# A change to a kernel

A Trainium2 kernel in raw Bass. Each change is traced through the code before it is run; then its result is given, and at the end why.

## The inputs

From the reference program:

~~~python
kernel_name = 'mk_metaformer_d1_conv_nhwc512_r4_fe1062'
_drawn_inputs = setup_inputs
def setup_inputs(seed: int=0):
    np.random.seed(seed)
    _w = jnp.asarray
    def _rec_inputs():
        import jax
        import jax.numpy as jnp
        _gk = jax.random.key(seed)
        x = -0.000125 + 0.9999 * jax.random.normal(jax.random.fold_in(_gk, 1), (16, 16, 16, 128), jnp.float32)
        return x
    x = _rec_inputs()
    def _L0_conv_setup():
        import jax, jax.numpy as jnp
        import numpy as np
        B, H, W, C = (16, 16, 16, 128)
        DIM, VDIM = (64, 64)
        key = jax.random.key(seed)
        ks = jax.random.split(key, 5)
        s = 0.02
        return {'x': jax.random.normal(ks[0], (B, H, W, C), jnp.float32), 'Wq': jax.random.normal(ks[1], (C, DIM), jnp.float32) * s, 'bq': jnp.zeros((DIM,), jnp.float32), 'Wk': jax.random.normal(ks[2], (C, VDIM), jnp.float32) * s, 'bk': jnp.zeros((VDIM,), jnp.float32), 'Wv': jax.random.normal(ks[3], (C, VDIM), jnp.float32) * s, 'bv': jnp.zeros((VDIM,), jnp.float32), 'Wr': jax.random.normal(ks[4], (DIM, C), jnp.float32) * s, 'br': jnp.zeros((C,), jnp.float32)}
    _L0_conv_all = _L0_conv_setup()
    _L0_conv_in = {k: v for k, v in _L0_conv_all.items() if k in ('Wq', 'bq', 'Wk', 'bk', 'Wv', 'bv', 'Wr', 'br')}
    del _L0_conv_all
    def _L0_ffn_setup():
        import jax, jax.numpy as jnp
        import numpy as np
        NUM_EXPERTS = 8
        TOP_K = 2
        key = jax.random.key(seed)
        ks = jax.random.split(key, 6)
        B, S, D, F, E = (2, 512, 128, 384, NUM_EXPERTS)
        scale = 0.02
        return {'x': jax.random.normal(ks[0], (B, S, D), dtype=jnp.float32), 'Wg': jax.random.normal(ks[1], (D, E), dtype=jnp.float32) * scale, 'W1': jax.random.normal(ks[2], (E, D, F), dtype=jnp.float32) * scale, 'W2': jax.random.normal(ks[3], (E, F, D), dtype=jnp.float32) * scale, 'W3': jax.random.normal(ks[4], (E, D, F), dtype=jnp.float32) * scale, 'b3': jax.random.normal(ks[5], (E, F), dtype=jnp.float32) * scale}
    _L0_ffn_all = _L0_ffn_setup()
    _L0_ffn_in = {k: v for k, v in _L0_ffn_all.items() if k in ('Wg', 'W1', 'W2', 'W3', 'b3')}
    del _L0_ffn_all
    return {'x': x, 'L0_conv_Wq': _L0_conv_in['Wq'], 'L0_conv_bq': _L0_conv_in['bq'], 'L0_conv_Wk': _L0_conv_in['Wk'], 'L0_conv_bk': _L0_conv_in['bk'], 'L0_conv_Wv': _L0_conv_in['Wv'], 'L0_conv_bv': _L0_conv_in['bv'], 'L0_conv_Wr': _L0_conv_in['Wr'], 'L0_conv_br': _L0_conv_in['br'], 'L0_ffn_Wg': _L0_ffn_in['Wg'], 'L0_ffn_W1': _L0_ffn_in['W1'], 'L0_ffn_W2': _L0_ffn_in['W2'], 'L0_ffn_W3': _L0_ffn_in['W3'], 'L0_ffn_b3': _L0_ffn_in['b3']}
def setup_inputs(seed=0):
    import zlib
    import numpy as np
    out = dict(_drawn_inputs(seed))
    spreads = {'L0_conv_bq': (0.0, 0.8),
     'L0_conv_bk': (0.0, 0.8),
     'L0_conv_bv': (0.0, 0.8),
     'L0_conv_br': (0.0, 0.1)}
    factors = {'L0_conv_Wq': 8.0,
     'L0_conv_Wk': 8.0,
     'L0_conv_Wv': 8.0,
     'L0_conv_Wr': 8.0,
     'L0_ffn_Wg': 8.0,
     'L0_ffn_W1': 7.884,
     'L0_ffn_W2': 7.832,
     'L0_ffn_W3': 7.863,
     'L0_ffn_b3': 8.0}
    for name, (base, spread) in spreads.items():
        noise = np.random.default_rng([zlib.crc32(name.encode()), seed]).standard_normal(out[name].shape)
        drawn = base * np.exp(spread * noise) if base else spread * noise
        out[name] = jnp.asarray(drawn.astype(out[name].dtype))
    for name, factor in factors.items():
        out[name] = (out[name] * factor).astype(out[name].dtype)
    return out
~~~

## The kernel

This version passes the check below. Parts that the changes do not touch are left out, as marked.

~~~python
from contextlib import ExitStack
import concourse.bass as bass
from concourse import mybir
F32 = mybir.dt.float32
F32R = mybir.dt.float32r
BF16 = mybir.dt.bfloat16
I32 = mybir.dt.int32
U32 = mybir.dt.uint32
ALU = mybir.AluOpType
ACT = mybir.ActivationFunctionType
AX = mybir.AxisListType
P = 128
LN_C_EPS = 1e-6
LN_T_EPS = 1e-5
def ds(start, size):
    return slice(start, start + size) if isinstance(start, int) else bass.ds(start, size)
class Step:
    def __init__(self, pair, offset):
        self.pair, self.offset = pair, offset
        self.par = offset % 2
        self.half = pair + offset // 2
        self.n = pair * 2 + offset
    def shift(self, k):
        return Step(self.pair, self.offset + k)
class Slot:
    def __init__(self, rnd, offset, ring, tiles):
        self.rnd, self.offset, self.size, self.tiles = rnd, offset, ring, tiles
        self.n = rnd * ring + offset
        self.par = offset % 2
        self.ring = offset % ring
        self.round = rnd + offset // ring
    def shift(self, k):
        return Slot(self.rnd, self.offset + k, self.size, self.tiles)
    def has(self, k):
        return not isinstance(self.n, int) or 0 <= self.n + k < self.tiles
def build(nc, x, Wq, bq, Wk, bk, Wv, bv, Wr, br, Wg, W1, W2, W3, b3, out):
    B, H, W, C = x.shape
    TOK = B * H * W
    NT = TOK // P
    DIM = Wq.shape[1]
    VDIM = Wk.shape[1]
    E, _, F = W1.shape
    TPU = 4
    NU = NT // TPU
    IMG = H * W
    K = 2
    KF = F // P
    REGION = TOK + P
    NS = (K * TOK + E * (P - 1)) // P
    SPARE = NS - K * TOK // P
    ROW = P + 2
    RING = 10
    DEST, WEIGHT = P, P + 1
# ... lines 54 to 56 left out
    sorted_rows = nc.dram_tensor("sorted_rows", [E * REGION + SPARE * P, ROW], F32)
    result_rows = nc.dram_tensor("result_rows", [K * TOK + (E + SPARE) * P, P], F32)
    with ExitStack() as ctx:
        def sb(name, shape, dt=F32):
            return ctx.enter_context(nc.sbuf_tensor(name, shape, dt))
        def sem(name):
            return ctx.enter_context(nc.semaphore(name))
        bank = [ctx.enter_context(nc.psum_tensor(f"bank{i}", [P, 512], F32)) for i in range(8)]
        ident = sb("ident", [P, P])
        earlier = sb("earlier", [P, P], BF16)
# ... lines 67 to 79 left out
        bq_col = sb("bq_col", [DIM, 1])
        wr = sb("wr", [DIM, C])
        br_all = sb("br_all", [P, C])
        wq_t = sb("wq_t", [DIM, C])
        wqr = sb("wqr", [P, C])
        bq_wide = sb("bq_wide", [DIM, P])
        bqr = sb("bqr", [P, C])
        wg = sb("wg", [P, E])
        w_all = sb("w_all", [P, E, 3, F])
        w_hi = sb("w_hi", [P, E, 3, F], F32R)
        w_lo = sb("w_lo", [P, E, 3, F], F32R)
        b3_all = sb("b3_all", [P, E, F])
        x_all = sb("x_all", [P, NT, C])
        x1_all = x_all
        stats = sb("stats", [P, 2, TPU, 6])
        mean_var = sb("mean_var", [P, 2, TPU, 2])
        var_eps = sb("var_eps", [P, 2, TPU])
        power = sb("power", [P, 2, TPU])
        rstd = sb("rstd", [P, 2, TPU])
        shift = sb("shift", [P, 2, TPU])
        xn = [sb(f"xn{i}", [P, TPU, C]) for i in range(2)]
        xn_t = sb("xn_t", [P, TPU * P])
# ... lines 102 to 137 left out
        slot_expert = sb("slot_expert", [1, NS], I32)
        xs = [sb(f"xs{i}", [P, ROW]) for i in range(RING)]
        xs_hi = [sb(f"xs_hi{i}", [P, P], F32R) for i in range(2)]
        xs_lo = [sb(f"xs_lo{i}", [P, P], F32R) for i in range(2)]
        silu_h = [sb(f"silu_h{i}", [P, F]) for i in range(2)]
        gate = [sb(f"gate{i}", [P, F]) for i in range(2)]
        act_rows = [sb(f"act_rows{i}", [P, F]) for i in range(2)]
        act_hi = [sb(f"act_hi{i}", [P, F], F32R) for i in range(2)]
        act_lo = [sb(f"act_lo{i}", [P, F], F32R) for i in range(2)]
        w_flat = w_all[:].rearrange("p e j f -> p (e j f)")
        UC = TPU * C
        ys = [w_flat[:, 8 * UC + i * P:8 * UC + (i + 1) * P] for i in range(RING)]
        y0 = [w_flat[:, (0 + i) * UC:(1 + i) * UC] for i in range(2)]
        y1 = [w_flat[:, (2 + i) * UC:(3 + i) * UC] for i in range(2)]
        half_sum = [w_flat[:, (4 + i) * UC:(5 + i) * UC] for i in range(2)]
        res = [w_flat[:, (6 + i) * UC:(7 + i) * UC] for i in range(2)]
        pool_consts = sem("pool_consts")
        dve_consts = sem("dve_consts")
        small_in = sem("small_in")
        expert_in = sem("expert_in")
        w_hi_ready = sem("w_hi_ready")
        w_lo_ready = sem("w_lo_ready")
        wq_t_ps = sem("wq_t_ps")
# ... lines 161 to 204 left out
        waited_dve = sem("waited_dve")
        waited_pool = sem("waited_pool")
        waited_pe = sem("waited_pe")
        counts_ps = sem("counts_ps")
# ... lines 209 to 211 left out
        xs_in = [sem(f"xs_in{i}") for i in range(RING)]
        xst_ps = sem("xst_ps")
        xs_hi_ready = sem("xs_hi_ready")
        xs_lo_ready = sem("xs_lo_ready")
        h_ps = sem("h_ps")
        g_ps = sem("g_ps")
        silu_ready = sem("silu_ready")
        gate_ready = sem("gate_ready")
        act_ready = sem("act_ready")
        actt_ps = sem("actt_ps")
        act_hi_ready = sem("act_hi_ready")
        act_lo_ready = sem("act_lo_ready")
        y_ps = sem("y_ps")
        y_sb = sem("y_sb")
        y_out = [sem(f"y_out{i}") for i in range(RING)]
        y_in = [sem(f"y_in{i}") for i in range(2)]
        half_ready = sem("half_ready")
        res_ready = sem("res_ready")
        out_done = [sem(f"out_done{i}") for i in range(2)]
        POOL_CONSTS = 7
        EXPERT_LOADS = 16 * (3 + KF)
        SCATTERS = K * TPU
        block = ctx.enter_context(nc.Block())
        def at_least(eng, semaphore, value):
            if not (isinstance(value, int) and value <= 0):
                eng.wait_ge(semaphore, value)
        def wait_in_front(eng, own, *waits):
            for semaphore, value in waits:
                eng.wait_ge(semaphore, value)
            eng.sem_inc(own, 1)
        class units:
            @staticmethod
            def has(u):
                return not isinstance(u.n, int) or 0 <= u.n < NU
            @staticmethod
            def upto(n):
                return min(n, NU) if isinstance(n, int) else n
            @staticmethod
            def read(n):
                return [] if isinstance(n, int) and n <= 0 else [(rstd_ready, n), (shift_ready, n)]
        def run_units(eng, iteration):
            for i in range(-1, 2):
                iteration(Step(0, i))
            with eng.Fori(1, NU // 2 - 1) as q:
                iteration(Step(q, 0))
                iteration(Step(q, 1))
            for i in range(NU - 2, NU + 1):
                iteration(Step(0, i))
        def run_slots(eng, step, before=None):
            if before is not None:
                before(Slot(0, 0, RING, NS))
            rounds = (NS - 1) // RING
            for o in range(RING):
                step(Slot(0, o, RING, NS))
            with eng.Fori(1, rounds) as q:
                for o in range(RING):
                    step(Slot(q, o, RING, NS))
            for n in range(rounds * RING, NS + 2):
                step(Slot(0, n, RING, NS))
        @block.sync
        def _(sp):
            def load_x(u):
                at_least(sp, x_in[u.par], u.half * 16)
                sp.dma_start(x_all[:, ds(u.n * TPU, TPU), :].rearrange("p (b s) c -> p b (s c)", s=2),
                             x_tok[:, ds(u.n * 2, 2), :]).then_inc(x_in[u.par], 16)
            load_x(Step(0, 0))
            load_x(Step(0, 1))
            with sp.Fori(1, NU // 2) as q:
                load_x(Step(q, 0))
                load_x(Step(q, 1))
            sp.dma_start(w_all[:, :, 0, :], W1.rearrange("e c f -> c e f")).then_inc(expert_in, 16)
            sp.dma_start(w_all[:, :, 1, :], W3.rearrange("e c f -> c e f")).then_inc(expert_in, 16)
            for k in range(KF):
                sp.dma_start(w_all[:, :, 2, k * C:(k + 1) * C],
# ... lines 286 to 292 left out
            def free_rows(u):
                sp.wait_ge(scattered[u.par], u.half * (16 * SCATTERS) + 16 * SCATTERS)
                sp.sem_inc(rows_free, 1)
            sp.sem_inc(rows_free, 2)
# ... lines 297 to 300 left out
            for e in range(E):
                n_rows = sp.value_load(count_i[0:1, e:e + 1], min_val=0, max_val=TOK)
                sp.dma_start(sorted_rows[ds(n_rows + e * REGION, P), :], pad_rows[:, e, :]).then_inc(pads_in, 16)
            sp.wait_ge(pads_in, 16 * (E + SPARE))
            for i in range(2):
                sp.wait_ge(scattered[i], 16 * SCATTERS * (NU // 2))
            sp.wait_ge(table_ready, 1)
            def load_rows(q, b):
                s = q * RING + b
                at_least(sp, y_out[b], q * 16)
                first = sp.value_load(slot_row[0:1, ds(s, 1)], min_val=0, max_val=E * REGION + (SPARE - 1) * P)
                sp.dma_start(xs[b][:], sorted_rows[ds(first, P), :]).then_inc(xs_in[b], 16)
            for b in range(RING):
                load_rows(0, b)
# ... lines 315 to 319 left out
            for b in range(RING):
                sp.wait_ge(y_out[b], 16 * ((NS - b + RING - 1) // RING))
            def load_results(u):
                at_least(sp, res_ready, u.n - 1)
                for k, y in ((0, y0), (1, y1)):
                    src = result_rows[ds(u.n * TPU * P + k * TOK, TPU * P), :]
                    sp.dma_start(y[u.par][:].rearrange("p (b m) -> p b m", b=2),
                                 src.rearrange("(b p s) c -> p b (s c)", p=P, s=2)).then_inc(y_in[u.par], 16)
# ... lines 328 to 333 left out
        def _(pe):
            def weights_product():
                nc.tensor.transpose(bank[4][0:DIM, 0:P], wq[:], ident[:]).then_inc(wq_t_ps, 1)
                pe.wait_ge(wq_t_sb, 1)
                nc.tensor.matmul(bank[5][:, 0:C], wq_t[:], wr[:], start=True, stop=True).then_inc(wqr_ps, 1)
                pe.wait_ge(bq_wide_ready, 1)
                nc.tensor.matmul(bank[6][:, 0:C], bq_wide[:], wr[:], start=True, stop=True).then_inc(wqr_ps, 1)
            def transpose_xn(u):
                pe.wait_ge(xn_ready, u.n + 1)
                at_least(pe, xnt_sb, u.n)
                for t in range(TPU):
                    last = nc.tensor.transpose(bank[0][:, t * P:(t + 1) * P], xn[u.par][:, t, :], ident[:])
                last.then_inc(xnt_ps, 1)
            def project_kv(u):
                pe.wait_ge(xnt_sb, u.n + 1)
                at_least(pe, exp_done, u.n)
                nc.tensor.matmul(bank[1][:], wkv[:], xn_t[:], start=True, stop=True).then_inc(kv_ps, 1)
            def transpose_probs(u):
                wait_in_front(pe, waited_pe, (probs_ready, u.n + 1), *([(pk_sb, u.n)] if units.has(u.shift(-1)) else []))
                for t in range(TPU):
                    last = nc.tensor.transpose(bank[2][:, t * VDIM:(t + 1) * VDIM],
                                               probs[u.par][0:VDIM, t // 2, (t % 2) * P:(t % 2 + 1) * P],
                                               ident[0:VDIM, 0:VDIM])
                last.then_inc(pk_ps, 1)
            def weigh_tokens(u):
                pe.wait_ge(pk_sb, u.n + 1)
                at_least(pe, mix_sb, u.n)
                for m in range(2):
                    for s in range(2):
                        last = nc.tensor.matmul(bank[3][:, m * VDIM:(m + 1) * VDIM], xn[u.par][:, 2 * m + s, :],
                                                pk[:, 2 * m + s, :], start=(s == 0), stop=(s == 1))
                last.then_inc(xk_ps, 1)
            def mix_channels(u):
                pe.wait_ge(xk_sb, u.n + 1)
                at_least(pe, wqr_sb, 2)
                for m in range(2):
                    last = nc.tensor.matmul(bank[3][VDIM:P, P + m * C:P + (m + 1) * C],
                                            xk[:, m * VDIM:(m + 1) * VDIM], wqr[:], start=True, stop=True)
                last.then_inc(mix_ps, 1)
            def attend(u):
                pe.wait_ge(mix_sb, u.n + 1)
                at_least(pe, x1_ready, u.n)
                for t in range(TPU):
                    m, s = t // 2, t % 2
                    o = bank[4][:, t * C:(t + 1) * C]
                    last = nc.tensor.matmul(o, probs[u.par][VDIM:P, m, s * P:(s + 1) * P],
                                            mix[VDIM:P, m * C:(m + 1) * C], start=True, stop=True)
                last.then_inc(attn_ps, 1)
            def transpose_tn(u):
                pe.wait_ge(tn_ready, u.n + 1)
                at_least(pe, tnt_sb, u.n)
                for t in range(TPU):
                    last = nc.tensor.transpose(bank[5][:, t * P:(t + 1) * P], row_buf[u.par][:, t, 0, 0:C], ident[:])
                last.then_inc(tnt_ps, 1)
            def route(u):
                pe.wait_ge(tnt_sb, u.n + 1)
                at_least(pe, rows_ready, u.n)
                for t in range(TPU):
                    last = nc.tensor.matmul(bank[6][:, t * E:(t + 1) * E], tn_t[:, t * P:(t + 1) * P], wg[:],
                                            start=True, stop=True)
                last.then_inc(logits_ps, 1)
# ... lines 395 to 407 left out
            def iteration(i):
# ... lines 409 to 420 left out
                if units.has(old):
                    route(old)
                    rank(old)
            pe.wait_ge(small_in, 16 * 9)
            pe.wait_ge(pool_consts, POOL_CONSTS)
            weights_product()
            run_units(pe, iteration)
            pe.wait_ge(rows_ready, NU)
            nc.tensor.matmul(bank[7][:, 0:E], all_ones[:], seen[:], start=True, stop=True).then_inc(counts_ps, 1)
            pe.wait_ge(table_ready, 1)
            pe.wait_ge(w_lo_ready, E)
            def transpose_rows(s, b):
                pe.wait_ge(xs_in[b], 16 * s.round + 16)
                at_least(pe, xs_lo_ready, s.n)
                nc.tensor.transpose(bank[0][:, 0:P], xs[b][:, 0:P], ident[:]).then_inc(xst_ps, 1)
            def expert(w, e, j):
                return w[:, ds(e, 1), j, :].rearrange("p a f -> p (a f)")
            def up(s):
                e = pe.value_load(slot_expert[0:1, ds(s.n, 1)], min_val=0, max_val=E - 1)
                hi, lo = xs_hi[s.par][:], xs_lo[s.par][:]
                pe.wait_ge(xs_hi_ready, s.n + 1)
                at_least(pe, silu_ready, s.n - 1)
                at_least(pe, gate_ready, s.n - 1)
                for j in range(2):
                    o = bank[1 + 2 * j + s.par][:, 0:F]
                    nc.tensor.matmul(o, hi, expert(w_hi, e, j), start=True, stop=False)
                    nc.tensor.matmul(o, hi, expert(w_lo, e, j), start=False, stop=False)
                pe.wait_ge(xs_lo_ready, s.n + 1)
                for j in range(2):
                    o = bank[1 + 2 * j + s.par][:, 0:F]
                    nc.tensor.matmul(o, lo, expert(w_hi, e, j), start=False, stop=True).then_inc((h_ps, g_ps)[j], 1)
            def transpose_act(s):
                pe.wait_ge(act_ready, s.n + 1)
                at_least(pe, act_lo_ready, s.n - 1)
                for k in range(KF):
                    last = nc.tensor.transpose(bank[5 + s.par][:, k * P:(k + 1) * P],
                                               act_rows[s.par][:, k * P:(k + 1) * P], ident[:])
                last.then_inc(actt_ps, 1)
            def down(s):
                e = pe.value_load(slot_expert[0:1, ds(s.n, 1)], min_val=0, max_val=E - 1)
                pe.wait_ge(act_hi_ready, s.n + 1)
                at_least(pe, y_sb, s.n)
                terms = [(act_hi, w_hi), (act_hi, w_lo), (act_lo, w_hi)]
                for i, (a, w) in enumerate(terms):
                    if a is act_lo:
                        pe.wait_ge(act_lo_ready, s.n + 1)
                    for k in range(KF):
                        last = nc.tensor.matmul(bank[7][:, 0:C], a[s.par][:, k * P:(k + 1) * P],
                                                w[:, ds(e, 1), 2, k * C:(k + 1) * C].rearrange("p a c -> p (a c)"),
                                                start=(i == 0 and k == 0), stop=(i == 2 and k == KF - 1))
                last.then_inc(y_ps, 1)
            def step(s):
                if s.has(1):
                    transpose_rows(s.shift(1), s.shift(1).ring)
                if s.has(0):
                    up(s)
                if s.has(-1):
                    transpose_act(s.shift(-1))
                if s.has(-2):
                    down(s.shift(-2))
            run_slots(pe, step, lambda s: transpose_rows(s, 0))
        @block.scalar
        def _(act):
            for dst, src in ((wkv[:, 0:VDIM], Wk), (wkv[:, VDIM:P], Wv), (wq[:], Wq), (wr[:], Wr), (wg[:], Wg),
                             (bkv[0:VDIM, :], bk.unsqueeze(1)), (bkv[VDIM:P, :], bv.unsqueeze(1)),
                             (bq_col[:], bq.unsqueeze(1)), (br_all[:], br.partition_broadcast(P))):
                act.dma_start(dst, src).then_inc(small_in, 16)
            def copy_products():
                act.wait_ge(wq_t_ps, 1)
                nc.scalar.activation(wq_t[:], bank[4][0:DIM, 0:P], ACT.Copy).then_inc(wq_t_sb, 1)
                act.wait_ge(wqr_ps, 2)
                nc.scalar.activation(wqr[:], bank[5][:, 0:C], ACT.Copy).then_inc(wqr_sb, 1)
                nc.scalar.activation(bqr[:], bank[6][:, 0:C], ACT.Copy).then_inc(wqr_sb, 1)
            def normalise_x(u):
                act.wait_ge(shift_ready, u.n + 1)
                at_least(act, xk_ps, u.n - 1)
                for t in range(TPU):
                    last = nc.scalar.activation(xn[u.par][:, t, :],
                                                x_all[:, ds(u.n * TPU + t, 1), :].rearrange("p a c -> p (a c)"),
                                                ACT.Identity, bias=shift[:, 0, t:t + 1], scale=rstd[:, 0, t:t + 1])
                last.then_inc(xn_ready, 1)
            def copy_xnt(u):
                act.wait_ge(xnt_ps, u.n + 1)
                at_least(act, kv_ps, u.n)
                nc.scalar.activation(xn_t[:], bank[0][:], ACT.Copy).then_inc(xnt_sb, 1)
            def exp_kv(u):
                act.wait_ge(kv_bias, u.n + 1)
                at_least(act, probs_ready, u.n)
                for m in range(2):
                    last = nc.scalar.activation(exps[:, m, :], bank[1][:, m * IMG:(m + 1) * IMG], ACT.Exp,
                                                bias=exp_bias[:, m:m + 1], accum_out=exp_sum[:, m:m + 1])
                last.then_inc(exp_done, 1)
            def copy_pk(u):
                act.wait_ge(pk_ps, u.n + 1)
                at_least(act, xk_ps, u.n)
                nc.scalar.activation(pk[:], bank[2][:, 0:TPU * VDIM].rearrange("p (t v) -> p t v", t=TPU),
                                     ACT.Copy).then_inc(pk_sb, 1)
            def copy_xk(u):
                act.wait_ge(xk_ps, u.n + 1)
                at_least(act, mix_ps, u.n)
                nc.scalar.activation(xk[:], bank[3][:, 0:P], ACT.Copy).then_inc(xk_sb, 1)
            def normalise_t(u):
                act.wait_ge(shift_ready, u.n + 3)
                act.wait_ge(rows_free, u.n + 1)
                for t in range(TPU):
                    last = nc.scalar.activation(
                        row_buf[u.par][:, t, :, 0:C],
                        x1_all[:, ds(u.n * TPU + t, 1), :].broadcast_to([P, K, C]),
                        ACT.Identity, bias=shift[:, 1, t:t + 1], scale=rstd[:, 1, t:t + 1])
                last.then_inc(tn_ready, 1)
            def copy_tnt(u):
                act.wait_ge(tnt_ps, u.n + 1)
                at_least(act, logits_ps, u.n)
                nc.scalar.activation(tn_t[:], bank[5][:], ACT.Copy).then_inc(tnt_sb, 1)
            def round_weights(u):
                act.wait_ge(expert_in, EXPERT_LOADS)
                nc.scalar.activation(w_hi[:, ds(u.n, 1), :, :].rearrange("p a j f -> p (a j f)"),
                                     w_all[:, ds(u.n, 1), :, :].rearrange("p a j f -> p (a j f)"),
                                     ACT.Copy).then_inc(w_hi_ready, 1)
            def exp_gap(u):
                act.wait_ge(gap_ready, u.n + 1)
                nc.scalar.activation(gap_exp[:], gap[:], ACT.Exp).then_inc(gap_exp_ready, 1)
            def iteration(i):
                new, old = i.shift(1), i.shift(-1)
                if units.has(i):
                    copy_pk(i)
                    copy_xk(i)
# ... lines 548 to 555 left out
                if units.has(new):
                    exp_kv(new)
                if units.has(old):
                    exp_gap(old)
                    round_weights(old)
            copy_products()
            run_units(act, iteration)
            def copy_rows_t(s):
                act.wait_ge(xst_ps, s.n + 1)
                at_least(act, g_ps, s.n - 1)
                at_least(act, xs_lo_ready, s.n - 1)
                nc.scalar.activation(xs_hi[s.par][:], bank[0][:, 0:P], ACT.Copy).then_inc(xs_hi_ready, 1)
            def silu(s):
                act.wait_ge(h_ps, s.n + 1)
                at_least(act, act_ready, s.n - 1)
                nc.scalar.activation(silu_h[s.par][:], bank[1 + s.par][:, 0:F], ACT.Silu).then_inc(silu_ready, 1)
            def copy_act_t(s):
                act.wait_ge(actt_ps, s.n + 1)
                at_least(act, y_ps, s.n - 1)
                nc.scalar.activation(act_hi[s.par][:], bank[5 + s.par][:, 0:F], ACT.Copy).then_inc(act_hi_ready, 1)
            def scale_result(s):
                act.wait_ge(y_ps, s.n + 1)
                at_least(act, y_out[s.ring], s.round * 16)
                nc.scalar.activation(ys[s.ring][:], bank[7][:, 0:C], ACT.Copy,
                                     scale=xs[s.ring][:, WEIGHT:WEIGHT + 1]).then_inc(y_sb, 1)
            def step(s):
                if s.has(1):
                    copy_rows_t(s.shift(1))
                if s.has(-2):
                    copy_act_t(s.shift(-2))
                if s.has(0):
                    silu(s)
                if s.has(-2):
                    scale_result(s.shift(-2))
            run_slots(act, step, copy_rows_t)
            def store(u):
                act.wait_ge(res_ready, u.n + 1)
                act.dma_start(out_tok[:, ds(u.n * 2, 2), :],
                              res[u.par][:].rearrange("p (b m) -> p b m", b=2)).then_inc(out_done[u.par], 16)
# ... lines 595 to 600 left out
        def _(dve):
# ... lines 602 to 611 left out
            def after(ins, semaphore, value):
                ins.then_inc(semaphore, 1)
                dve.wait_ge(semaphore, value)
            def stats_of_x(u):
                wait_in_front(dve, waited_dve, (x_in[u.par], u.half * 16 + 16))
                for t in range(TPU):
                    last = nc.vector.bn_stats(stats[:, 0, t, :],
                                              x_all[:, ds(u.n * TPU + t, 1), :].rearrange("p a c -> p (a c)"))
                last.then_inc(bn_c_steps, 1)
                wait_in_front(dve, waited_dve, (bn_c_steps, u.n * 2 + 1), *units.read(u.n))
                for t in range(TPU):
                    last = nc.vector.bn_aggr(mean_var[:, 0, t, :], stats[:, 0, t, :])
                last.then_inc(bn_c_steps, 1)
# ... lines 625 to 634 left out
            def find_shift(m):
                dve.wait_ge(rstd_ready, m.n + 1)
                at_least(dve, xn_ready, units.upto(m.n))
                at_least(dve, tn_ready, m.n - 2)
                nc.vector.scalar_tensor_tensor(out=shift[:], in0=mean_var[:, :, :, 0], scalar=-1.0, in1=rstd[:],
                                               op0=ALU.mult, op1=ALU.mult).then_inc(shift_ready, 1)
            def add_br(u):
                dve.wait_ge(xn_ready, u.n + 1)
                nc.vector.tensor_tensor(x1_all[:, ds(u.n * TPU, TPU), :], x_all[:, ds(u.n * TPU, TPU), :],
                                        br_all[:].unsqueeze(1).broadcast_to([P, TPU, C]),
                                        ALU.add).then_inc(x_br_ready, 1)
            def add_mix_bias(u):
                dve.wait_ge(mix_ps, u.n + 1)
                at_least(dve, attn_ps, u.n)
                nc.vector.tensor_tensor(mix[VDIM:P, :].rearrange("p (m c) -> p m c", m=2),
                                        bank[3][VDIM:P, P:P + 2 * C].rearrange("p (m c) -> p m c", m=2),
                                        bqr[VDIM:P, :].unsqueeze(1).broadcast_to([VDIM, 2, C]),
                                        ALU.add).then_inc(mix_sb, 1)
            def max_kv(u):
                dve.wait_ge(kv_ps, u.n + 1)
                after(nc.vector.tensor_reduce(col_max[:], bank[1][:].rearrange("p (m n) -> p m n", m=2), AX.X,
                                              ALU.max), max_steps, u.n * 2 + 1)
                after(nc.vector.tensor_scalar(neg_max[:], col_max[:], bkv[:, 0:1], -1.0, ALU.add, ALU.mult),
                      max_steps, u.n * 2 + 2)
                nc.vector.tensor_scalar(exp_bias[:], neg_max[:], bkv[:, 0:1], None, ALU.add).then_inc(kv_bias, 1)
            def normalise_probs(u):
                dve.wait_ge(exp_done, u.n + 1)
                after(nc.vector.reciprocal(inv_sum[:], exp_sum[:]), sum_steps, u.n + 1)
                at_least(dve, attn_ps, u.n - 1)
                for m in range(2):
                    last = nc.vector.tensor_scalar(probs[u.par][:, m, :], exps[:, m, :], inv_sum[:, m:m + 1], None, ALU.mult)
                last.then_inc(probs_ready, 1)
            def add_x(u):
                dve.wait_ge(attn_ps, u.n + 1)
                dve.wait_ge(x_br_ready, u.n + 1)
                nc.vector.tensor_tensor(x1_all[:, ds(u.n * TPU, TPU), :],
                                        bank[4][:].rearrange("p (t c) -> p t c", t=TPU),
                                        x1_all[:, ds(u.n * TPU, TPU), :], ALU.add).then_inc(x1_ready, 1)
            def choose(u):
                wait_in_front(dve, waited_dve, (logits_ps, u.n + 1))
                for t in range(TPU):
                    last = nc.vector.max(top[:, t, :], bank[6][:, t * E:(t + 1) * E])
                after(last, pick_steps, u.n * 3 + 1)
                nc.vector.tensor_tensor(gap[:], top[:, :, 1], top[:, :, 0], ALU.subtract).then_inc(gap_ready, 1)
                for t in range(TPU):
                    last = nc.vector.max_index(top_idx[:, t, :], top[:, t, :], bank[6][:, t * E:(t + 1) * E])
                after(last, pick_steps, u.n * 3 + 2)
                after(nc.vector.tensor_tensor(
                    chosen[:], iota_e[:].unsqueeze(1).unsqueeze(1).broadcast_to([P, K, TPU, E]),
                    top_idx[:, :, 0:K].rearrange("p t k -> p k t").unsqueeze(3).broadcast_to([P, K, TPU, E]),
                    ALU.is_equal), pick_steps, u.n * 3 + 3)
                nc.vector.tensor_tensor(member[:], chosen[:, 0], chosen[:, 1], ALU.add).then_inc(member_ready, 1)
            def split_weights(u):
                dve.wait_ge(w_hi_ready, u.n + 1)
                nc.vector.tensor_tensor(w_lo[:, ds(u.n, 1), :, :].rearrange("p a j f -> p (a j f)"),
                                        w_all[:, ds(u.n, 1), :, :].rearrange("p a j f -> p (a j f)"),
                                        w_hi[:].bitcast(F32)[:, ds(u.n, 1), :, :].rearrange("p a j f -> p (a j f)"),
                                        ALU.subtract).then_inc(w_lo_ready, 1)
            def weigh_and_place(u):
                rows_i = row_buf[u.par][:].bitcast(I32)
                dve.wait_ge(rows_free, u.n + 1)
                nc.vector.tensor_copy(rows_i[:, :, :, DEST], dest_ids[:, ds(u.n * TPU, TPU), :])
                dve.wait_ge(gap_exp_ready, u.n + 1)
                after(nc.vector.tensor_scalar(gap_den[:], gap_exp[:], 1.0, None, ALU.add), weight_steps, u.n * 2 + 1)
                after(nc.vector.reciprocal(row_buf[u.par][:, :, 0, WEIGHT], gap_den[:]), weight_steps, u.n * 2 + 2)
                nc.vector.tensor_tensor(row_buf[u.par][:, :, 1, WEIGHT], gap_exp[:], row_buf[u.par][:, :, 0, WEIGHT],
                                        ALU.mult)
                dve.wait_ge(rank_ps, u.n + 1)
                after(nc.vector.tensor_tensor(place[:], bank[7][:, 0:TPU * E].rearrange("p (t e) -> p t e", e=E),
                                              region[:].unsqueeze(1).broadcast_to([P, TPU, E]), ALU.add),
                      place_steps, u.n * 3 + 1)
                after(nc.vector.tensor_tensor(place_of[:].rearrange("p (k t) e -> p k t e", k=K), chosen[:],
                                              place[:].unsqueeze(1).broadcast_to([P, K, TPU, E]), ALU.mult),
                      place_steps, u.n * 3 + 2)
                with nc.allow_low_precision("whole numbers below 2^24, and sums of up to four ones"):
                    nc.vector.tensor_reduce(position[u.par][:], place_of[:], AX.X, ALU.add)
                    after(nc.vector.tensor_reduce(member_sum[:], member[:].rearrange("p t e -> p e t"), AX.X, ALU.add),
                          place_steps, u.n * 3 + 3)
                nc.vector.tensor_tensor(seen[:], seen[:], member_sum[:], ALU.add).then_inc(rows_ready, 1)
            def iteration(i):
                new, old = i.shift(1), i.shift(-1)
# ... lines 716 to 739 left out
            def link(ins):
                chain[0] += 1
                after(ins, table_steps, chain[0])
# ... lines 743 to 762 left out
            nc.vector.scalar_tensor_tensor(out=slot_row[:], in0=slot_in[:], scalar=float(P), in1=slot_base[:],
                                           op0=ALU.mult, op1=ALU.add).then_inc(table_ready, 1)
            dve.wait_ge(table_ready, 1)
            dve.wait_ge(expert_in, EXPERT_LOADS)
            def gated(s):
                e = dve.value_load(slot_expert[0:1, ds(s.n, 1)], min_val=0, max_val=E - 1)
                dve.wait_ge(g_ps, s.n + 1)
                nc.vector.tensor_tensor(gate[s.par][:], bank[3 + s.par][:, 0:F],
                                        b3_all[:, ds(e, 1), :].rearrange("p a f -> p (a f)"),
                                        ALU.add).then_inc(gate_ready, 1)
                dve.wait_ge(gate_ready, s.n + 1)
                dve.wait_ge(silu_ready, s.n + 1)
                at_least(dve, actt_ps, s.n - 1)
                nc.vector.tensor_tensor(act_rows[s.par][:], silu_h[s.par][:], gate[s.par][:],
                                        ALU.mult).then_inc(act_ready, 1)
            def split_rows(s):
                dve.wait_ge(xs_hi_ready, s.n + 1)
                at_least(dve, g_ps, s.n - 1)
                nc.vector.tensor_tensor(xs_lo[s.par][:], bank[0][:, 0:P], xs_hi[s.par][:].bitcast(F32),
                                        ALU.subtract).then_inc(xs_lo_ready, 1)
            def split_act(s):
                dve.wait_ge(act_hi_ready, s.n + 1)
                at_least(dve, y_ps, s.n - 1)
                nc.vector.tensor_tensor(act_lo[s.par][:], bank[5 + s.par][:, 0:F], act_hi[s.par][:].bitcast(F32),
                                        ALU.subtract).then_inc(act_lo_ready, 1)
            def step(s):
                if s.has(1):
                    split_rows(s.shift(1))
                if s.has(-2):
                    split_act(s.shift(-2))
                if s.has(0):
                    gated(s)
            run_slots(dve, step, split_rows)
            def combine(u):
                dve.wait_ge(y_in[u.par], u.half * 32 + 32)
                nc.vector.tensor_tensor(half_sum[u.par][:], y0[u.par][:], y1[u.par][:], ALU.add).then_inc(half_ready, 1)
                dve.wait_ge(half_ready, u.n + 1)
                at_least(dve, out_done[u.par], u.half * 16)
                nc.vector.tensor_tensor(res[u.par][:], half_sum[u.par][:],
                                        x1_all[:, ds(u.n * TPU, TPU), :].rearrange("p t c -> p (t c)"),
                                        ALU.add).then_inc(res_ready, 1)
            combine(Step(0, 0))
            combine(Step(0, 1))
# ... lines 806 to 809 left out
        def _(pool):
            nc.gpsimd.memset(ident[:], 0.0)
            nc.gpsimd.memset(earlier[:], 1.0)
            nc.gpsimd.memset(pad_rows[:], 0.0).then_inc(pool_steps, 1)
            pool.wait_ge(pool_steps, 1)
            nc.gpsimd.affine_select(out=ident[:], in_=ident[:], compare_op=ALU.not_equal, fill=1.0, base=0,
                                    pattern=[[-1, P]], channel_multiplier=1).then_inc(pool_consts, 1)
            nc.gpsimd.affine_select(out=earlier[:], in_=earlier[:], compare_op=ALU.is_gt, fill=0.0, base=0,
                                    pattern=[[1, P]], channel_multiplier=-1).then_inc(pool_consts, 1)
            nc.gpsimd.iota(iota_ei[:], [[1, E]], base=0, channel_multiplier=0).then_inc(pool_consts, 1)
            nc.gpsimd.iota(region_i[:], [[REGION, E]], base=0, channel_multiplier=0).then_inc(pool_consts, 1)
            nc.gpsimd.iota(dest_ids[:].rearrange("p (b s) k -> p b s k", s=2), [[2 * P, NT // 2], [1, 2], [TOK, K]],
                           base=0, channel_multiplier=2).then_inc(pool_consts, 1)
            nc.gpsimd.iota(iota_si[:], [[1, NS]], base=0, channel_multiplier=0).then_inc(pool_consts, 1)
            nc.gpsimd.iota(pad_rows[:].bitcast(I32)[:, :, DEST], [[P, E + SPARE]], base=K * TOK,
                           channel_multiplier=1).then_inc(pool_consts, 1)
            def scatter_rows(u):
                wait_in_front(pool, waited_pool, (tn_ready, u.n + 1), (rows_ready, u.n + 1))
                for k in range(K):
                    for t in range(TPU):
                        c = k * TPU + t
                        nc.gpsimd.indirect_dma_start(
                            out=sorted_rows.ap(),
                            out_offset=bass.IndirectOffsetOnAxis(ap=position[u.par][:, c:c + 1], axis=0),
                            in_=row_buf[u.par][:, t, k, :], in_offset=None).then_inc(scattered[u.par], 16)
            def find_rstd(m):
                if units.has(m):
                    pool.wait_ge(bn_c_steps, m.n * 2 + 2)
                at_least(pool, bn_t_steps, (m.n - 1) * 2)
                at_least(pool, xn_ready, units.upto(m.n))
                at_least(pool, tn_ready, m.n - 2)
                nc.gpsimd.tensor_tensor(var_eps[:], mean_var[:, :, :, 1], eps[:], ALU.add).then_inc(power_steps, 1)
                pool.wait_ge(power_steps, m.n + 1)
                nc.gpsimd.tensor_tensor(rstd[:], var_eps[:], power[:], ALU.pow).then_inc(rstd_ready, 1)
            def iteration(i):
                find_rstd(i.shift(1))
                if units.has(i.shift(-2)):
                    scatter_rows(i.shift(-2))
            pool.wait_ge(dve_consts, 1)
            run_units(pool, iteration)
            scatter_rows(Step(0, NU - 1))
            def scatter_results(s):
                wait_in_front(pool, waited_pool, (y_sb, s.n + 1))
                nc.gpsimd.indirect_dma_start(
                    out=result_rows.ap(),
                    out_offset=bass.IndirectOffsetOnAxis(ap=xs[s.ring][:].bitcast(I32)[:, DEST:DEST + 1], axis=0),
                    in_=ys[s.ring][:], in_offset=None).then_inc(y_out[s.ring], 16)
            with pool.Fori(0, NS // RING) as q:
                for o in range(RING):
                    scatter_results(Slot(q, o, RING, NS))
            for n in range(NS // RING * RING, NS):
                scatter_results(Slot(0, n, RING, NS))
INPUTS = ("x", "L0_conv_Wq", "L0_conv_bq", "L0_conv_Wk", "L0_conv_bk", "L0_conv_Wv", "L0_conv_bv", "L0_conv_Wr",
          "L0_conv_br", "L0_ffn_Wg", "L0_ffn_W1", "L0_ffn_W2", "L0_ffn_W3", "L0_ffn_b3")
def kernel(**inputs):
    import numpy as np
    import concourse.bacc as bacc
    from concourse.bass_utils import run_bass_kernel_spmd
    nc = bacc.Bacc("TRN2", target_bir_lowering=False, num_devices=1)
    arrays, args = {}, []
    for name in INPUTS:
        a = np.ascontiguousarray(inputs[name])
        arrays[f"{name}_dram"] = a
        args.append(nc.dram_tensor(f"{name}_dram", a.shape, mybir.dt.from_np(a.dtype), kind="ExternalInput").ap())
    out = nc.dram_tensor("out_dram", inputs["x"].shape, F32, kind="ExternalOutput").ap()
# ... lines 875 to 878 left out
~~~

## The check

Each version is built for the chip and then run in the instruction-level simulator with its race detector on. The run must end, and the outputs must be finite and agree with the reference within bounds. A version can fail by a data race, a semaphore race, a deadlock, NaN or inf, wrong values, a read of memory that it has not written, or a refusal by the build. The simulator fills memory that was never written with NaN and refuses most reads of bytes that still belong to an earlier tile.

## Change 1, to the kernel above

~~~diff
--- before.py
+++ after.py
@@ -86,8 +86,8 @@
         bqr = sb("bqr", [P, C])
         wg = sb("wg", [P, E])
         w_all = sb("w_all", [P, E, 3, F])
-        w_hi = sb("w_hi", [P, E, 3, F], F32R)
-        w_lo = sb("w_lo", [P, E, 3, F], F32R)
+        w_up = sb("w_up", [P, E, 2, 2, F], F32R)
+        w_down = sb("w_down", [P, E, KF, 2, C], F32R)
         b3_all = sb("b3_all", [P, E, F])
         x_all = sb("x_all", [P, NT, C])
         x1_all = x_all
@@ -147,6 +147,7 @@
         w_flat = w_all[:].rearrange("p e j f -> p (e j f)")
         UC = TPU * C
         ys = [w_flat[:, 8 * UC + i * P:8 * UC + (i + 1) * P] for i in range(RING)]
+        y_parts = [sb(f"y_parts{i}", [P, 2, C]) for i in range(2)]
         y0 = [w_flat[:, (0 + i) * UC:(1 + i) * UC] for i in range(2)]
         y1 = [w_flat[:, (2 + i) * UC:(3 + i) * UC] for i in range(2)]
         half_sum = [w_flat[:, (4 + i) * UC:(5 + i) * UC] for i in range(2)]
@@ -223,6 +224,7 @@
         act_lo_ready = sem("act_lo_ready")
         y_ps = sem("y_ps")
         y_sb = sem("y_sb")
+        y_sum = sem("y_sum")
         y_out = [sem(f"y_out{i}") for i in range(RING)]
         y_in = [sem(f"y_in{i}") for i in range(2)]
         half_ready = sem("half_ready")
@@ -429,56 +431,50 @@
             nc.tensor.matmul(bank[7][:, 0:E], all_ones[:], seen[:], start=True, stop=True).then_inc(counts_ps, 1)
             pe.wait_ge(table_ready, 1)
             pe.wait_ge(w_lo_ready, E)
-            def transpose_rows(s, b):
-                pe.wait_ge(xs_in[b], 16 * s.round + 16)
-                at_least(pe, xs_lo_ready, s.n)
-                nc.tensor.transpose(bank[0][:, 0:P], xs[b][:, 0:P], ident[:]).then_inc(xst_ps, 1)
-            def expert(w, e, j):
-                return w[:, ds(e, 1), j, :].rearrange("p a f -> p (a f)")
-            def up(s):
-                e = pe.value_load(slot_expert[0:1, ds(s.n, 1)], min_val=0, max_val=E - 1)
-                hi, lo = xs_hi[s.par][:], xs_lo[s.par][:]
-                pe.wait_ge(xs_hi_ready, s.n + 1)
-                at_least(pe, silu_ready, s.n - 1)
-                at_least(pe, gate_ready, s.n - 1)
-                for j in range(2):
-                    o = bank[1 + 2 * j + s.par][:, 0:F]
-                    nc.tensor.matmul(o, hi, expert(w_hi, e, j), start=True, stop=False)
-                    nc.tensor.matmul(o, hi, expert(w_lo, e, j), start=False, stop=False)
+            def load_expert(s):
+                return pe.value_load(slot_expert[0:1, ds(s.n, 1)], min_val=0, max_val=E - 1)
+            def transpose_rows(s):
+                pe.wait_ge(xs_in[s.ring], 16 * s.round + 16)
+                nc.tensor.transpose(bank[0][:, s.par * P:(s.par + 1) * P], xs[s.ring][:, 0:P],
+                                    ident[:]).then_inc(xst_ps, 1)
+            def up(s, e):
                 pe.wait_ge(xs_lo_ready, s.n + 1)
                 for j in range(2):
+                    w = [w_up[:, ds(e, 1), j, half, :].rearrange("p a f -> p (a f)") for half in range(2)]
                     o = bank[1 + 2 * j + s.par][:, 0:F]
-                    nc.tensor.matmul(o, lo, expert(w_hi, e, j), start=False, stop=True).then_inc((h_ps, g_ps)[j], 1)
+                    nc.tensor.matmul(o, xs_hi[s.par][:], w[0], start=True, stop=False)
+                    nc.tensor.matmul(o, xs_lo[s.par][:], w[0], start=False, stop=False)
+                    nc.tensor.matmul(o, xs_hi[s.par][:], w[1], start=False, stop=True).then_inc((h_ps, g_ps)[j], 1)
             def transpose_act(s):
                 pe.wait_ge(act_ready, s.n + 1)
-                at_least(pe, act_lo_ready, s.n - 1)
                 for k in range(KF):
                     last = nc.tensor.transpose(bank[5 + s.par][:, k * P:(k + 1) * P],
                                                act_rows[s.par][:, k * P:(k + 1) * P], ident[:])
                 last.then_inc(actt_ps, 1)
-            def down(s):
-                e = pe.value_load(slot_expert[0:1, ds(s.n, 1)], min_val=0, max_val=E - 1)
-                pe.wait_ge(act_hi_ready, s.n + 1)
-                at_least(pe, y_sb, s.n)
-                terms = [(act_hi, w_hi), (act_hi, w_lo), (act_lo, w_hi)]
-                for i, (a, w) in enumerate(terms):
-                    if a is act_lo:
-                        pe.wait_ge(act_lo_ready, s.n + 1)
-                    for k in range(KF):
-                        last = nc.tensor.matmul(bank[7][:, 0:C], a[s.par][:, k * P:(k + 1) * P],
-                                                w[:, ds(e, 1), 2, k * C:(k + 1) * C].rearrange("p a c -> p (a c)"),
-                                                start=(i == 0 and k == 0), stop=(i == 2 and k == KF - 1))
+            def down(s, e):
+                pe.wait_ge(act_lo_ready, s.n + 1)
+                at_least(pe, y_sb, s.n - 1)
+                o = s.par * 2 * C
+                for k in range(KF):
+                    w = w_down[:, ds(e, 1), k, :, :].rearrange("p a h c -> p (a h c)")
+                    nc.tensor.matmul(bank[7][:, o:o + 2 * C], act_hi[s.par][:, k * P:(k + 1) * P], w,
+                                     start=(k == 0), stop=False)
+                    last = nc.tensor.matmul(bank[7][:, o:o + C], act_lo[s.par][:, k * P:(k + 1) * P], w[:, 0:C],
+                                            start=False, stop=(k == KF - 1))
                 last.then_inc(y_ps, 1)
+            experts = {}
             def step(s):
                 if s.has(1):
-                    transpose_rows(s.shift(1), s.shift(1).ring)
+                    transpose_rows(s.shift(1))
                 if s.has(0):
-                    up(s)
+                    experts[s.offset] = load_expert(s)
+                    up(s, experts[s.offset])
                 if s.has(-1):
                     transpose_act(s.shift(-1))
                 if s.has(-2):
-                    down(s.shift(-2))
-            run_slots(pe, step, lambda s: transpose_rows(s, 0))
+                    old = s.shift(-2)
+                    down(old, experts[old.offset] if old.offset in experts else load_expert(old))
+            run_slots(pe, step, transpose_rows)
         @block.scalar
         def _(act):
             for dst, src in ((wkv[:, 0:VDIM], Wk), (wkv[:, VDIM:P], Wv), (wq[:], Wq), (wr[:], Wr), (wg[:], Wg),
@@ -534,8 +530,11 @@
                 nc.scalar.activation(tn_t[:], bank[5][:], ACT.Copy).then_inc(tnt_sb, 1)
             def round_weights(u):
                 act.wait_ge(expert_in, EXPERT_LOADS)
-                nc.scalar.activation(w_hi[:, ds(u.n, 1), :, :].rearrange("p a j f -> p (a j f)"),
-                                     w_all[:, ds(u.n, 1), :, :].rearrange("p a j f -> p (a j f)"),
+                nc.scalar.activation(w_up[:, ds(u.n, 1), :, 0, :].rearrange("p a j f -> p (a j) f"),
+                                     w_all[:, ds(u.n, 1), 0:2, :].rearrange("p a j f -> p (a j) f"),
+                                     ACT.Copy).then_inc(w_hi_ready, 1)
+                nc.scalar.activation(w_down[:, ds(u.n, 1), :, 0, :].rearrange("p a k c -> p (a k) c"),
+                                     w_all[:, ds(u.n, 1), 2, :].rearrange("p a (k c) -> p (a k) c", k=KF),
                                      ACT.Copy).then_inc(w_hi_ready, 1)
             def exp_gap(u):
                 act.wait_ge(gap_ready, u.n + 1)
@@ -564,7 +563,7 @@
                 act.wait_ge(xst_ps, s.n + 1)
                 at_least(act, g_ps, s.n - 1)
                 at_least(act, xs_lo_ready, s.n - 1)
-                nc.scalar.activation(xs_hi[s.par][:], bank[0][:, 0:P], ACT.Copy).then_inc(xs_hi_ready, 1)
+                nc.scalar.activation(xs_hi[s.par][:], bank[0][:, s.par * P:(s.par + 1) * P], ACT.Copy).then_inc(xs_hi_ready, 1)
             def silu(s):
                 act.wait_ge(h_ps, s.n + 1)
                 at_least(act, act_ready, s.n - 1)
@@ -575,8 +574,9 @@
                 nc.scalar.activation(act_hi[s.par][:], bank[5 + s.par][:, 0:F], ACT.Copy).then_inc(act_hi_ready, 1)
             def scale_result(s):
                 act.wait_ge(y_ps, s.n + 1)
-                at_least(act, y_out[s.ring], s.round * 16)
-                nc.scalar.activation(ys[s.ring][:], bank[7][:, 0:C], ACT.Copy,
+                at_least(act, y_sum, s.n - 1)
+                nc.scalar.activation(y_parts[s.par][:].rearrange("p a c -> p (a c)"),
+                                     bank[7][:, s.par * 2 * C:(s.par + 1) * 2 * C], ACT.Copy,
                                      scale=xs[s.ring][:, WEIGHT:WEIGHT + 1]).then_inc(y_sb, 1)
             def step(s):
                 if s.has(1):
@@ -685,10 +685,14 @@
                     ALU.is_equal), pick_steps, u.n * 3 + 3)
                 nc.vector.tensor_tensor(member[:], chosen[:, 0], chosen[:, 1], ALU.add).then_inc(member_ready, 1)
             def split_weights(u):
-                dve.wait_ge(w_hi_ready, u.n + 1)
-                nc.vector.tensor_tensor(w_lo[:, ds(u.n, 1), :, :].rearrange("p a j f -> p (a j f)"),
-                                        w_all[:, ds(u.n, 1), :, :].rearrange("p a j f -> p (a j f)"),
-                                        w_hi[:].bitcast(F32)[:, ds(u.n, 1), :, :].rearrange("p a j f -> p (a j f)"),
+                dve.wait_ge(w_hi_ready, u.n * 2 + 2)
+                nc.vector.tensor_tensor(w_up[:, ds(u.n, 1), :, 1, :].rearrange("p a j f -> p (a j) f"),
+                                        w_all[:, ds(u.n, 1), 0:2, :].rearrange("p a j f -> p (a j) f"),
+                                        w_up[:].bitcast(F32)[:, ds(u.n, 1), :, 0, :].rearrange("p a j f -> p (a j) f"),
+                                        ALU.subtract)
+                nc.vector.tensor_tensor(w_down[:, ds(u.n, 1), :, 1, :].rearrange("p a k c -> p (a k) c"),
+                                        w_all[:, ds(u.n, 1), 2, :].rearrange("p a (k c) -> p (a k) c", k=KF),
+                                        w_down[:].bitcast(F32)[:, ds(u.n, 1), :, 0, :].rearrange("p a k c -> p (a k) c"),
                                         ALU.subtract).then_inc(w_lo_ready, 1)
             def weigh_and_place(u):
                 rows_i = row_buf[u.par][:].bitcast(I32)
@@ -778,7 +782,7 @@
             def split_rows(s):
                 dve.wait_ge(xs_hi_ready, s.n + 1)
                 at_least(dve, g_ps, s.n - 1)
-                nc.vector.tensor_tensor(xs_lo[s.par][:], bank[0][:, 0:P], xs_hi[s.par][:].bitcast(F32),
+                nc.vector.tensor_tensor(xs_lo[s.par][:], bank[0][:, s.par * P:(s.par + 1) * P], xs_hi[s.par][:].bitcast(F32),
                                         ALU.subtract).then_inc(xs_lo_ready, 1)
             def split_act(s):
                 dve.wait_ge(act_hi_ready, s.n + 1)
@@ -849,12 +853,18 @@
             run_units(pool, iteration)
             scatter_rows(Step(0, NU - 1))
             def scatter_results(s):
-                wait_in_front(pool, waited_pool, (y_sb, s.n + 1))
+                pool.wait_ge(y_sb, s.n + 1)
+                at_least(pool, y_out[s.ring], s.round * 16)
+                nc.gpsimd.tensor_tensor(ys[s.ring][:], y_parts[s.par][:, 0, :], y_parts[s.par][:, 1, :],
+                                        ALU.add).then_inc(y_sum, 1)
+                wait_in_front(pool, waited_pool, (y_sum, s.n + 1))
                 nc.gpsimd.indirect_dma_start(
                     out=result_rows.ap(),
                     out_offset=bass.IndirectOffsetOnAxis(ap=xs[s.ring][:].bitcast(I32)[:, DEST:DEST + 1], axis=0),
                     in_=ys[s.ring][:], in_offset=None).then_inc(y_out[s.ring], 16)
-            with pool.Fori(0, NS // RING) as q:
+            for o in range(RING):
+                scatter_results(Slot(0, o, RING, NS))
+            with pool.Fori(1, NS // RING) as q:
                 for o in range(RING):
                     scatter_results(Slot(q, o, RING, NS))
             for n in range(NS // RING * RING, NS):
~~~

### Trace

1. Hunks in order.
 - `w_hi`/`w_lo` become `w_up` and `w_down`.
 - `y_parts` (two of [P,2,C]) and the semaphore `y_sum` are new.
 - PE: `transpose_rows` uses two halves of `bank[0]` and loses its `xs_lo_ready` wait. `up` loses its `silu_ready` and `gate_ready` waits. `transpose_act` loses `act_lo_ready`. `down` uses halves of `bank[7]` and waits `y_sb` at `s.n - 1`. `experts` keeps loaded ids.
 - ACT: `round_weights` makes two increments per expert; `copy_rows_t` reads a half; `scale_result` writes `y_parts`.
 - DVE: `split_weights` has two instructions; `split_rows` reads a half.
 - Pool: adds the parts into `ys`, then scatters; its first round is peeled.

2. Constants: TOK=4096, NT=32, NU=8, F=384, KF=3, NS=9208//128=71, SPARE=7. `rounds`=7, so the slot steps are 0..9, q=1..6, then 70, 71, 72. Old split weights: 2·8·3·384·4 = 73728 bytes per partition. New: 49152+24576 = 73728. `y_parts` adds 2048 bytes, a small growth.

3. Are all new weight bytes written before use? ACT fills high halves 0:2 of `w_up` and all k of `w_down`, incrementing `w_hi_ready` to 2(u+1). DVE waits `u.n * 2 + 2`: 2 for u=0, 16 for u=7. DVE writes both low halves, and only the second write increments `w_lo_ready`. The Trainium skill's PSUM page states that the VectorE queue is strict FIFO, so the second completion covers the first write. PE waits for 8. Shapes match: [P,2,384] and [P,3,128]. Closed.

4. Does `experts` return a stale id? In the loop body at o=0 the old offset is -2, and at o=1 it is -1. Neither is a key, so both reload at n=10q-2 and 10q-1. At o=2, key 0 was rewritten in this same body. In the tail, 68 and 69 reload, and 70 was stored at step 70. The right expert is used each time.

5. Is the `down` accumulation right? For each k, `act_hi` times 256 columns gives hi·hi and hi·lo; `act_lo` times `w[:, 0:C]` adds lo·hi to the first C. `start` at k=0 clears the written bits of the whole bank, but the other half's group has ended by PE order, and its data stay. Columns C:2C never see `stop=True`; the skill's PSUM page says the last flag has no observable effect. Pool's sum of the two scaled parts equals the old sum. The values hold.

6. New Pool work. `tensor_tensor` reads and writes SBUF only, in F32, which is legal there. Writing `ys` waits `y_out[s.ring]` at 16·round: 0 for slots 0..9, 16 for slot 10, 112 for slot 70, when seven scatters have incremented it. The scatter waits `y_sum` at s+1. `scale_result(s)` waits `y_sum` at s-1, so the sum of s-2 has freed that `y_parts` buffer. `ys` aliases `w_all`, whose last readers finished before `w_lo_ready` reached 8, which precedes every `y_ps`. No missing order here.

7. Removed waits of `up`. `up(s)` writes banks read by slot s-2. Step s-1 ran `transpose_act(s-2)`, which waited `act_ready` at s-1. The product behind it waited for both silu and gate of s-2. So s=2 is covered by `act_ready` ≥ 1. `transpose_act(s)` reuses `bank[5 + s.par]`; `down(s-2)` in the previous step waited `act_lo_ready` ≥ s-1. Both close.

8. `bank[7]`: can `down(s)` write one half while ACT reads s-1's half? Its `y_sb` wait gives only s-2. Yet `down(s)` also waits `act_lo_ready` ≥ s+1, which needs `act_hi` of s. ACT issues that copy in its step s+2, after `scale_result(s-1)` in step s+1. ScalarE is FIFO, so the read precedes the copy. For s=1: `scale_result(0)` in ACT step 2, `copy_act_t(1)` in step 3. Ordered from the first trip.

9. `bank[0]`: can `transpose_rows(s+1)` write one half while ACT or DVE reads slot s in the other? The removed line `at_least(pe, xs_lo_ready, s.n)` made slot s fully read first. In a middle trip, s=20: PE step 19 ended with `down(17)`, waiting `act_lo_ready` ≥ 18. DVE step 19 is `split_rows(20)`, then `split_act(17)`. So `split_rows(20)` precedes `down(17)`, which precedes `transpose_rows(21)`. Steady state is ordered by that chain.

10. The first trips lack `down`. Before the steps, PE issues `transpose_rows(0)` into columns 0:128. Step 0 then issues `transpose_rows(1)` into 128:256, waiting only `xs_in[1]` ≥ 16, a DMA completion. Meanwhile ACT, released by `xst_ps` ≥ 1, reads 0:128 of `bank[0]`, and DVE follows on `xs_hi_ready` ≥ 1. Neither read is ordered with the second transpose.
 - Step 1: `transpose_rows(2)` follows `up(0)`, which waited `xs_lo_ready` ≥ 1. Slot 1's readers remain unordered with it.
 - Step 2: `transpose_rows(3)` follows `up(1)` (`xs_lo_ready` ≥ 2) and `transpose_act(0)`; DVE's `gated(0)` comes before `split_rows(2)`. Slot 2's readers are unordered.
 - Step 3: `down(0)` ran in step 2 and waited `act_lo_ready` ≥ 1, a `split_act(0)` behind nothing later than `split_rows(3)`. From here the chain of step 9 holds.

11. Do ACT and DVE also meet there? `copy_rows_t(1)` waits `xst_ps` ≥ 2 and `xs_lo_ready` ≥ 0. The latter is no wait, so ACT may read slot 1's half while DVE reads slot 0's half of the same bank. The old transpose wait had prevented this as well.

12. Do disjoint columns excuse it? Each half is 512 bytes of one 2 KiB bank, over all 128 partitions. The skill's PSUM page says two engines in the same bank and quadrant at once raise a collision even at disjoint columns, reads against reads included, and that guarding must be per bank. The halves separate bytes, not banks.

13. Is a byte-level overwrite also open? `transpose_rows(2)` reuses slot 0's half after `xs_lo_ready` ≥ 1, so slot 0's readers are done. Bytes are safe; only the bank is shared.

14. Ranking: the new accesses of steps 3 to 8 close. The remaining fault is the unordered use of `bank[0]` by PE, ACT and DVE in the first three slots. It is a PSUM bank conflict left by the removed `xs_lo_ready` wait. The doubt is whether the opening transposes are judged by bank and by order rather than by bytes. The forecast is a race report at the start of the expert phase.

Verdict before the run: it fails with a data race (chance of passing: 36 in 100).

### Result

The version failed with a data race.

~~~text
PsumBankConflict: PSUM bank conflict (core 0): PE WRITE(bank0) and the earlier Activation READ(bank0) both use PSUM bank 0, partitions 0-31, and nothing orders them: the earlier instruction is Activation instruction #149 and engine PE is only synchronized with Activation instructions through #148.
Prior Instruction I-3058 : ACT Activation wait:S[xst_ps]>=1 out=[dt.float32r@xs_hi0_set:[[128, 128], [1, 128]]] in=[dt.float32@bank0_set:[[512, 128], [1, 128]], 0, 1, 0] func=ActivationFunctionType.Copy  update:S[xs_hi_ready]++1
Current Instruction I-1021 :  PE Matmult wait:S[xs_in1]>=16 out=[dt.float32@bank0_set+128:[[512, 128], [1, 128]]] in=[dt.float32@ident_set:[[128, 128], [1, 128]], dt.float32@xs1_set:[[130, 128], [1, 128]]] start_tensor_calc=True stop_tensor_calc=True is_transpose=True tile_size=(128, 128) tile_position=(0, 0)  update:S[xst_ps]++1
~~~

## Trying a fix

Step 10 found this. PE instruction I-1021 is `transpose_rows` of slot 1, writing `bank[0]` columns 128:256 after only `xs_in1` >= 16. Activation I-3058 is slot 0's `copy_rows_t`. The removed `xs_lo_ready` wait must return, since it follows both slot readers and also separates step 11's ACT and DVE reads.

~~~diff
--- before.py
+++ after.py
@@ -436,4 +436,5 @@
             def transpose_rows(s):
                 pe.wait_ge(xs_in[s.ring], 16 * s.round + 16)
+                at_least(pe, xs_lo_ready, s.n)
                 nc.tensor.transpose(bank[0][:, s.par * P:(s.par + 1) * P], xs[s.ring][:, 0:P],
                                     ident[:]).then_inc(xst_ps, 1)
~~~

Slot 1's transpose now waits for `split_rows(0)`, which itself waits for ACT's copy; every later slot repeats this. No cycle arises, because both readers of slot s are issued one step before the transpose of slot s+1, and slot 0 skips the wait. The halves stay. The risk is a fault hidden behind the early stop, chiefly the split accumulation in `bank[7]`, whose columns C:2C never see `stop=True`. Steps 7 and 8 hold, so passing is likely. Chance of passing: 85 in 100.

The patched version passed the check.

The pass confirms that the restored `at_least(pe, xs_lo_ready, s.n)` orders slot s's readers before the next transpose, and it bears out steps 7 and 8. The patched version was not run on a chip. The patch cures the fault. It adds order only before the transposes of slots 1 to 3, because the chain of step 9 already orders the later ones; PE can therefore never write one half of `bank[0]` while the other half is read. The removed wait need not itself return: by the printed code, issuing `up(s)` before `transpose_rows(s.shift(1))` in PE's `step` would mend the fault too, because `up(s)` already waits `xs_lo_ready` at `s.n + 1`. That version was not run.

## Why change 1 failed

The deciding rule is on the Trainium skill's PSUM page: engines are kept apart per bank and quadrant, not per byte, so halving `bank[0]` by columns separates nobody. Before the change, the wait that it removed protected these lines, from the first slot on.

A chip is at risk too. The PSUM page reports a collision error and mostly wrong read data when a TensorE write and a ScalarE read overlap in one bank and quadrant, disjoint columns included. Whether these two overlap in time on a chip was not run.

The trace in hindsight. The forecast was right. Step 10 decided it and step 12 supplied the bank rule; both hold. The result settles step 14's doubt: the checker judges by bank, not bytes.

The later pairs in step 10 (slots 1 and 2) and the ACT with DVE pair in step 11 were not reached by the failing run, which stopped at the first. The patched version has none of them, because each next transpose waits for both readers of the slot before it. It keeps the accumulation into the halves of `bank[7]`, so its pass bears out step 5 as well.

To carry over. When a PSUM buffer is double-buffered by columns inside one bank and a wait for its readers is dropped, check that any two accesses to the bank by different engines in the same quadrant are still ordered, two reads included, whichever halves they touch, and run the first trips by hand, where later pipeline stages do not yet supply that order.
